# A change to a kernel

A Trainium2 kernel in raw Bass. Each change is traced through the code before it is run; then its result is given, and at the end why.

## The inputs

From the reference program:

~~~python
kernel_name = 'mk_recurrent_d1_jaxref_r4_e9a0b2'
~~~

The reference program's inputs, by name, type and shape:

~~~text
L0_attn_x: float32 [4, 1024, 256]
L0_attn_W_in: float32 [8, 1024, 256]
L0_attn_conv_w: float32 [8, 512, 4]
L0_attn_conv_b: float32 [8, 512]
L0_attn_W_x: float32 [8, 48, 512]
L0_attn_W_dt: float32 [8, 512, 16]
L0_attn_b_dt: float32 [8, 512]
L0_attn_A_log: float32 [8, 512, 16]
L0_attn_D_par: float32 [8, 512]
L0_attn_W_out: float32 [8, 256, 512]
L0_ffn_Wr: float32 [256, 8]
L0_ffn_W1: float32 [8, 256, 1024]
L0_ffn_b1: float32 [8, 1024]
L0_ffn_W2: float32 [8, 1024, 256]
L0_ffn_b2: float32 [8, 256]
~~~

## The kernel

This version passes the check below. Parts that the changes do not touch are left out, as marked.

~~~python
from contextlib import ExitStack
import numpy as np
# ... lines 3 to 8 stand in the diff
P = 128
LAYERS, BATCH, SEQ, D = 8, 4, 1024, 256
INNER, STATES, TAPS, RANK = 512, 16, 4, 16
TOK = BATCH * SEQ
T = 512
TC = T // P
CB = INNER // P
DB = D // P
HALVES = SEQ // T
ITERS = LAYERS * BATCH
UPL = BATCH * HALVES
# ... lines 20 to 25 stand in the diff
ON_GPSIMD = [2, 5, 7, 10, 13]
ON_VECTOR = [n for n in range(STATES) if n not in ON_GPSIMD]
NV, NG = len(ON_VECTOR), len(ON_GPSIMD)
COL_A = 0
COL_W = COL_A + CB * STATES
COL_CB = COL_W + CB * TAPS
COL_DT = COL_CB + CB
# ... lines 33 to 36 left out
FRONT_BANKS = 3
assert FRONT % FRONT_BANKS == 0
FRONT_ACT, FRONT_VEC = FRONT - CB, CB
BACK = CB + DB
SCAN_0 = CB
DBU_0 = 2 * CB
HT_0 = 2 * TC
BACK_0 = BACK * UPL
def act_reads(U, item):
# ... lines 46 to 113 stand in the diff
        sem = lambda name: ctx.enter_context(nc.semaphore(name))
        w_in_sb = sb("w_in_sb", [P, DB, 2 * INNER])
        w_x_sb = sb("w_x_sb", [P, CB, RANK + 2 * STATES])
        w_dt_sb = sb("w_dt_sb", [RANK, INNER])
        w_out_sb = sb("w_out_sb", [P, CB, D])
        params = sb("params", [P, LAYERS, NPAR])
        cur = [sb(f"cur{h}", [P, NPAR]) for h in range(2)]
        u = [sb(f"u{h}", [P, CB, T]) for h in range(2)]
        zs = [sb(f"zs{h}", [P, CB, T]) for h in range(2)]
# ... lines 123 to 126 left out
        alive = sb("alive", [P, T])
# ... lines 128 to 145 left out
        ps_b = ctx.enter_context(nc.psum_tensor("ps_b", [P, 2, T], F32))
        ps_s = ctx.enter_context(nc.psum_tensor("ps_s", [P, 2, INNER], F32))
        ps_f = ctx.enter_context(nc.psum_tensor("ps_f", [P, FRONT_BANKS, 512], F32))
        ps_k = ctx.enter_context(nc.psum_tensor("ps_k", [P, 512], F32))
        par_in, par_set = sem("par_in"), sem("par_set")
        w_in_in, w_x_in, w_out_in = sem("w_in_in"), sem("w_x_in"), sem("w_out_in")
        front_ready, front_act, front_vec = sem("front_ready"), sem("front_act"), sem("front_vec")
        halo_set, xpad_set, conv_step, conv_done = sem("halo_set"), sem("xpad_set"), sem("conv_step"), sem("conv_done")
        th_set, u_done = sem("th_set"), sem("u_done")
        exp_done, log_done, soft_step = sem("exp_done"), sem("log_done"), sem("soft_step")
        delta_done = sem("delta_done")
        over_part = sem("over_part")
        over_set, over_counted, over_read, dead_set = sem("over_set"), sem("over_counted"), sem("over_read"), sem("dead_set")
        alive_set, alive_out, xm_set = sem("alive_set"), sem("alive_out"), sem("xm_set")
        par_exp, pool_waited = sem("par_exp"), sem("pool_waited")
        cur_set, duB_done, duB_turned, decay_done = sem("cur_set"), sem("duB_done"), sem("duB_turned"), sem("decay_done")
        scanned, state_turned, carried = sem("scanned"), sem("state_turned"), sem("carried")
        yv_added, prod_done, yg_added, y_done = sem("yv_added"), sem("prod_done"), sem("yg_added"), sem("y_done")
        back_ready, back_read, gated_done = sem("back_ready"), sem("back_read"), sem("gated_done")
        block = ctx.enter_context(nc.Block())
# ... lines 166 to 172 left out
        def _(sp):
            sp.dma_start(params[:], par).then_inc(par_in, 16)
            def store_alive(U, h, it):
                sp.wait_ge(alive_set, U + 1)
                sp.dma_start(alive_dram[:, bass.ds((it % BATCH) * SEQ + h * T, T)], alive[0:1, :]).then_inc(alive_out, 16)
            def load_in(layer):
                sp.dma_start(w_in_sb[:], w_in[:, :, bass.ds(layer * 2 * INNER, 2 * INNER)]).then_inc(w_in_in, 16)
            def load_x(layer):
                sp.dma_start(w_x_sb[:], w_x[:, :, bass.ds(layer * (RANK + 2 * STATES), RANK + 2 * STATES)]).then_inc(w_x_in, 16)
                sp.dma_start(w_dt_sb[:], w_dt[:, bass.ds(layer * INNER, INNER)]).then_inc(w_x_in, 16)
            def load_out(layer):
                sp.dma_start(w_out_sb[:], w_out[:, :, bass.ds(layer * D, D)]).then_inc(w_out_in, 16)
            def stores(layer):
                for b in range(BATCH):
                    for h in range(HALVES):
                        store_alive((layer * BATCH + b) * HALVES + h, h, b)
            load_in(0)
            load_x(0)
            load_out(0)
            with sp.Fori(1, LAYERS) as layer:
                stores(layer - 1)
                sp.wait_ge(front_ready, (layer * UPL - 1) * FRONT + Z_IN + CB)
                load_in(layer)
                sp.wait_ge(front_ready, (layer * UPL - 1) * FRONT + DT_IN + CB)
                load_x(layer)
                sp.wait_ge(back_ready, layer * UPL * BACK)
                load_out(layer)
            stores(LAYERS - 1)
            sp.wait_ge(alive_out, 16 * LAYERS * UPL)
        @block.gpsimd
        def _(pool):
            def wait_counted(semaphore, count):
                pool.wait_ge(semaphore, count)
                pool.sem_inc(pool_waited, 1)
            def unit(U, h, it, more):
                for n in range(STATES + 2):
                    if n < STATES:
                        for t in range(TC):
                            if n == 0:
                                wait_counted(front_act, act_reads(U, DU_T + t))
                            if t == 0:
                                wait_counted(duB_turned, U * STATES * CB + CB * n + CB)
                            nc.gpsimd.tensor_scalar(duB[n % 2][:, t, :], duT[:, t, :],
                                                    bc[h][:, t * 2 * STATES + n:t * 2 * STATES + n + 1], 1.0,
                                                    ALU.mult, ALU.mult).then_inc(duB_done, 1)
                    if n - 2 in ON_GPSIMD[1:]:
                        g = ON_GPSIMD.index(n - 2)
                        for t in range(TC):
                            pool.wait_ge(prod_done, U * TC * NG + TC * g + t + 1)
                            if g > 1:
                                pool.wait_ge(yg_added, U * TC * (NG - 1) + TC * (g - 2) + t + 1)
                            nc.gpsimd.tensor_tensor(yg[:, t, :], yg[:, t, :], prod[:, t % 2, :], ALU.add).then_inc(yg_added, 1)
            units(pool, unit)
        @block.scalar
        def _(act):
# ... lines 228 to 244 left out
            def relu_abs(U, h, j):
                bias = cur[h][:, COL_DT + j:COL_DT + j + 1]
# ... lines 247 to 291 left out
            def unit(U, h, it, more):
                for n in range(STATES + 1):
                    if n < STATES:
                        for j in range(CB):
# ... lines 296 to 299 left out
                            nc.scalar.activation(decay[:, j, :], delta[h][:, j, :], ACT.Exp,
                                                 scale=cur[h][:, a:a + 1]).then_inc(decay_done, 1)
# ... lines 302 to 502 left out
        def _(pe):
            def bank(U, item):
                before = item - FRONT_BANKS
# ... lines 506 to 512 left out
            def count_over(U, h):
                pe.wait_ge(over_set, U + 1)
                pe.wait_ge(back_read, BACK_0 + BACK * U - (BACK if h == 1 else 2 * BACK))
                for k in range(DB):
                    last = nc.tensor.matmul(ps_k[:], ones_mat[:], xm[:, k, :], start=(k == 0), stop=(k == DB - 1))
                last.then_inc(over_counted, 1)
            def in_proj(U, h, it, item):
# ... lines 520 to 523 left out
                for k in range(DB):
                    last = nc.tensor.matmul(out, w_in_sb[:, k, item * P:(item + 1) * P],
                                            xm[:, k, :], start=(k == 0), stop=(k == DB - 1))
                last.then_inc(front_ready, 1)
            def dt_raw_proj(U, h, it):
# ... lines 529 to 531 left out
                for k in range(CB):
                    last = nc.tensor.matmul(out[0:RANK, :], w_x_sb[:, k, 0:RANK], u[h][:, k, :],
                                            start=(k == 0), stop=(k == CB - 1))
                last.then_inc(front_ready, 1)
            def bc_proj(U, h):
                out = bank(U, BC_IN)
                for t in range(TC):
                    for k in range(CB):
                        last = nc.tensor.matmul(out[:, t * 2 * STATES:(t + 1) * 2 * STATES],
# ... lines 541 to 547 left out
            def turn_du(U, t):
                pe.wait_ge(delta_done, U + 2)
                out = bank(U, DU_T + t)
                for j in range(CB):
                    last = nc.tensor.transpose(out[:, j * P:(j + 1) * P], du[:, j, t * P:(t + 1) * P], ident[:])
# ... lines 553 to 568 left out
            def turn_duB(U, n, j):
# ... lines 570 to 572 left out
                for t in range(TC):
                    last = nc.tensor.transpose(ps_b[:, j % 2, t * P:(t + 1) * P], duB[n % 2][:, t, j * P:(j + 1) * P], ident[:])
                last.then_inc(duB_turned, 1)
            def turn_state(U, n, t):
# ... lines 577 to 585 left out
                for j in range(CB):
                    last = nc.tensor.transpose(ps_s[:, t % 2, j * P:(j + 1) * P], state[n % 2][:, j, t * P:(t + 1) * P], ident[:])
                last.then_inc(state_turned, 1)
            def turn_y(U, j, counts):
                pe.wait_ge(y_done, TC * U + 2 * TC)
                if j == 0:
                    pe.wait_ge(over_read, counts)
                pe.wait_ge(back_read, BACK_0 + BACK * U + j)
                for t in range(TC):
                    last = nc.tensor.transpose(ps_k[:, t * P:(t + 1) * P], yv[:, t, j * P:(j + 1) * P], ident[:])
                last.then_inc(back_ready, 1)
            def out_proj(U, it, k):
# ... lines 598 to 600 left out
                for j in range(CB):
                    last = nc.tensor.matmul(ps_k[:], w_out_sb[:, j, k * P:(k + 1) * P], gated[:, j, :],
                                            start=(j == 0), stop=(j == CB - 1))
                last.then_inc(back_ready, 1)
            def unit(U, h, it, more):
# ... lines 606 to 629 left out
                if h == 1:
                    for j in range(CB):
                        turn_y(U, j, U + 2 if more else U + 1)
                    for k in range(DB):
                        out_proj(U, it, k)
            pe.sem_inc(duB_turned, DBU_0)
            pe.sem_inc(state_turned, HT_0)
            count_over(0, 0)
            for n in range(STATES + 1):
# ... lines 639 to 696 stand in the diff
                sp.dma_start(xt[s % 2][:], x_v[s]).then_inc(x_in[s % 2], 16)
                if s:
                    sp.wait_ge(final, s)
                    sp.dma_start(out_v[s - 1], gate[(s - 1) % 2][:]).then_inc(stored[(s - 1) % 2], 16)
            sp.wait_ge(final, STEPS)
            sp.dma_start(out_v[STEPS - 1], gate[(STEPS - 1) % 2][:]).then_inc(stored[(STEPS - 1) % 2], 16)
            for i in range(2):
# ... lines 704 to 747 stand in the diff
                    for k in range(DB):
                        c = (i % 2) * D + k * P
                        last = nc.tensor.transpose(ps_h[:, (s % 2) * 2 + i // 2, c:c + P],
                                                   clean[s % 2][:, k, i * P:(i + 1) * P], ident[:])
# ... lines 752 to 815 stand in the diff
                    dve.wait_ge(cleaned, s)
                nc.vector.tensor_tensor(valid[:], src, src, ALU.is_equal)
# ... lines 818 to 824 stand in the diff
                if s + 1 < STEPS:
                    clean_up(s + 1)
                dve.wait_ge(s_turned, s + 1)
                dve.wait_ge(gate_set, TC * (s + 1))
                flat = lambda a: a[:].rearrange("p i d -> p (i d)")
# ... lines 830 to 847 stand in the diff
    a = {name.removeprefix("L0_"): np.asarray(v) for name, v in inputs.items()}
    def blocks(w, n):
        w = w.reshape(w.shape[:-2] + (n, P, w.shape[-1]))
        w = w[None] if w.ndim == 3 else w
        return np.ascontiguousarray(w.transpose(2, 1, 0, 3).reshape(P, n, -1))
    by_channel = lambda v: v.reshape(LAYERS, CB, P, -1).transpose(2, 0, 1, 3).reshape(P, LAYERS, -1)
    arrays = {
        "x": a["attn_x"].reshape(TOK, D),
        "w_in": blocks(a["attn_W_in"].transpose(0, 2, 1), DB),
        "w_x": blocks(a["attn_W_x"].transpose(0, 2, 1), CB),
        "w_dt": a["attn_W_dt"].transpose(2, 0, 1).reshape(RANK, LAYERS * INNER),
        "w_out": blocks(a["attn_W_out"].transpose(0, 2, 1), CB),
        "par": np.concatenate([by_channel(a["attn_" + n]) for n in ("A_log", "conv_w", "conv_b", "b_dt", "D_par")], axis=2),
        "wr": blocks(a["ffn_Wr"], DB),
        "w1": blocks(a["ffn_W1"], DB),
        "b1": a["ffn_b1"].reshape(EXPERTS * FB, P).T,
        "w2": blocks(a["ffn_W2"], FB),
        "b2": a["ffn_b2"].reshape(1, EXPERTS * D),
    }
# ... lines 867 to 873 stand in the diff
    got = run_bass_kernel_spmd(nc, [arrays], core_ids=[0])
    return got.results[0]["out"].reshape(BATCH, SEQ, D)
~~~

## The check

Each version is built for the chip and then run in the instruction-level simulator with its race detector on. The run must end, and the outputs must be finite and agree with the reference within bounds. A version can fail by a data race, a semaphore race, a deadlock, NaN or inf, wrong values, a read of memory that it has not written, or a refusal by the build. The simulator fills memory that was never written with NaN and refuses most reads of bytes that still belong to an earlier tile. The race detector takes semaphore waits and drains, with what follows from them, as order. Queue order serves between TensorE's matmuls and transposes, except in the row-tile case below; on another engine it does not order a compute instruction's write after an earlier compute instruction's read, whatever the distance. It also counts as data races, when nothing orders them, two engines on one PSUM bank and 32-partition quadrant, reads included; two matmuls from different row tiles of one tiling mode into one bank and quadrant; and two Pool instructions in which different Q7 cores both read or both write the same 16 partitions, the cores being counted from each operand's start partition. A wait on an engine's compute instruction covers its earlier compute instructions. Most reads of SBUF or PSUM bytes last written under another tensor's name are refused, padding included.

## Change 1, to the kernel above

~~~diff
--- before.py
+++ after.py
@@ -3,6 +3,7 @@
 import concourse.bass as bass
 from concourse import mybir
 F32 = mybir.dt.float32
+I32 = mybir.dt.int32
 ALU = mybir.AluOpType
 ACT = mybir.ActivationFunctionType
 AX_X = mybir.AxisListType.X
@@ -20,6 +21,8 @@
 EXPERTS, FF = 8, 1024
 FB = FF // P
 NTILE = TOK // P
+BLOCKS = (TOK + EXPERTS * (P - 1)) // P
+CONSTS = 4 + EXPERTS + NTILE + BLOCKS
 EPS = 1e-5
 FLT_MAX = float(np.finfo(np.float32).max)
 LIMIT = 1e7
@@ -46,68 +49,315 @@
     return FRONT_ACT * (U + 1) + item + 1 - (CB if item >= Z_IN + CB else 0)
 def vec_reads(U, j):
     return FRONT_VEC * (U + 1) + j + 1
-def normalise(nc, x, xn_dram, xres, ident):
+def experts(nc, x, xs_dram, ys_dram, wr, w1, b1, w2, b2, xres, ident, slot, pmax):
     with ExitStack() as ctx:
-        sb = lambda name, shape: ctx.enter_context(nc.sbuf_tensor(name, shape, F32))
+        sb = lambda name, shape, dt=F32: ctx.enter_context(nc.sbuf_tensor(name, shape, dt))
         sem = lambda name: ctx.enter_context(nc.semaphore(name))
-        xt = sb("ln_x", [P, NTILE, D])
-        stats = sb("ln_stats", [P, NTILE, nc.vector.BN_STATS_DIM])
-        mv = sb("ln_mv", [P, NTILE, 2])
-        std = sb("ln_std", [P, NTILE])
-        rstd = sb("ln_rstd", [P, NTILE])
-        eps = sb("ln_eps", [P, 1])
-        ps = ctx.enter_context(nc.psum_tensor("ln_ps", [P, 4, 512], F32))
-        x_in, id_set, stats_done, mv_done = sem("x_in"), sem("id_set"), sem("stats_done"), sem("mv_done")
-        eps_set, std_done, rstd_done = sem("eps_set"), sem("std_done"), sem("rstd_done")
-        xn_done, turned, kept, xn_out = sem("xn_done"), sem("turned"), sem("kept"), sem("xn_out")
-        block = ctx.enter_context(nc.Block())
-        @block.sync
-        def _(sp):
-            sp.dma_start(xt[:], x.rearrange("(i p) d -> p i d", p=P)).then_inc(x_in, 16)
-            sp.wait_ge(kept, NTILE)
-            sp.dma_start(xn_dram, xres[:]).then_inc(xn_out, 16)
-            sp.wait_ge(xn_out, 16)
-        @block.gpsimd
-        def _(pool):
-            nc.gpsimd.memset(ident[:], 0.0).then_inc(id_set, 1)
-            pool.wait_ge(id_set, 1)
-            nc.gpsimd.affine_select(out=ident[:], in_=ident[:], compare_op=ALU.not_equal, fill=1.0,
-                                    base=0, pattern=[[-1, P]], channel_multiplier=1).then_inc(id_set, 1)
-        @block.vector
-        def _(dve):
-            nc.vector.memset(eps[:], EPS).then_inc(eps_set, 1)
-            dve.wait_ge(x_in, 16)
-            for i in range(NTILE):
-                nc.vector.bn_stats(stats[:, i, :], xt[:, i, :]).then_inc(stats_done, 1)
-            for i in range(NTILE):
-                dve.wait_ge(stats_done, i + 1)
-                nc.vector.bn_aggr(mv[:, i, :], stats[:, i, :]).then_inc(mv_done, 1)
-            dve.wait_ge(std_done, 1)
-            nc.vector.reciprocal(rstd[:], std[:]).then_inc(rstd_done, 1)
-            dve.wait_ge(rstd_done, 1)
-            for i in range(NTILE):
-                nc.vector.tensor_scalar(xt[:, i, :], xt[:, i, :], mv[:, i, 0:1], rstd[:, i:i + 1],
-                                        ALU.subtract, ALU.mult).then_inc(xn_done, 1)
-        @block.scalar
-        def _(act):
-            act.wait_ge(eps_set, 1)
-            act.wait_ge(mv_done, NTILE)
-            nc.scalar.activation(std[:], mv[:, :, 1], ACT.Sqrt, bias=eps[:, 0:1]).then_inc(std_done, 1)
-            for i in range(NTILE):
-                act.wait_ge(turned, i + 1)
-                nc.scalar.activation(xres[:, :, i * P:(i + 1) * P],
-                                     ps[:, i % 4, 0:D].rearrange("p (k t) -> p k t", k=DB),
-                                     ACT.Copy).then_inc(kept, 1)
-        @block.tensor
-        def _(pe):
-            pe.wait_ge(id_set, 2)
-            for i in range(NTILE):
-                pe.wait_ge(xn_done, i + 1)
-                if i >= 4:
-                    pe.wait_ge(kept, i - 3)
-                for k in range(DB):
-                    last = nc.tensor.transpose(ps[:, i % 4, k * P:(k + 1) * P], xt[:, i, k * P:(k + 1) * P], ident[:])
-                last.then_inc(turned, 1)
+        w1_sb = sb("w1_sb", [P, EXPERTS, DB, FF])
+        w2_sb = sb("w2_sb", [P, EXPERTS, FB, D])
+        b1_sb = sb("b1_sb", [P, EXPERTS * FB])
+        b2_sb = sb("b2_sb", [1, EXPERTS * D])
+        wr_sb = sb("wr_sb", [P, DB, EXPERTS])
+        block_of = sb("block_of", [P, BLOCKS], I32)
+        ones_row = sb("ones_row", [1, P])
+        x_in, id_set, early_in, late_in = sem("x_in"), sem("id_set"), sem("early_in"), sem("late_in")
+        small_in, moved = sem("small_in"), sem("moved")
+        xt = w2_sb[:, EXPERTS // 2:].rearrange("p e f d -> p (e f d)").rearrange("p (i d) -> p i d", d=D)
+        with ExitStack() as inner:
+            sb = lambda name, shape, dt=F32: inner.enter_context(nc.sbuf_tensor(name, shape, dt))
+            sem = lambda name: inner.enter_context(nc.semaphore(name))
+            stats = sb("ln_stats", [P, NTILE, nc.vector.BN_STATS_DIM])
+            mv = sb("ln_mv", [P, NTILE, 2])
+            std = sb("ln_std", [P, NTILE])
+            rstd = sb("ln_rstd", [P, NTILE])
+            eps = sb("ln_eps", [P, 1])
+            before = sb("before", [P, P])
+            ones = sb("ones", [P, P])
+            step = sb("step", [P, EXPERTS, NTILE])
+            block_no = sb("block_no", [P, BLOCKS, EXPERTS])
+            order = sb("order", [P, NTILE, EXPERTS])
+            prob = sb("prob", [P, NTILE, EXPERTS])
+            mark = sb("mark", [P, NTILE, EXPERTS])
+            chosen = sb("chosen", [P, EXPERTS, NTILE])
+            best = sb("best", [P, NTILE])
+            total = sb("total", [P, NTILE])
+            upto = sb("upto", [P, EXPERTS, NTILE])
+            place = sb("place", [P, EXPERTS, NTILE])
+            over = sb("over", [P, EXPERTS, NTILE])
+            blocks = sb("blocks", [P, EXPERTS])
+            ends = sb("ends", [P, EXPERTS])
+            starts = sb("starts", [P, EXPERTS])
+            past = sb("past", [P, BLOCKS, EXPERTS])
+            of_block = sb("of_block", [P, BLOCKS])
+            ps = inner.enter_context(nc.psum_tensor("ln_ps", [P, 4, 512], F32))
+            ps_r = inner.enter_context(nc.psum_tensor("ps_r", [P, 512], F32))
+            ps_w = inner.enter_context(nc.psum_tensor("ps_w", [P, 512], F32))
+            ps_n = inner.enter_context(nc.psum_tensor("ps_n", [P, 512], F32))
+            stats_done, mv_done, eps_set, std_done, rstd_done = sem("stats_done"), sem("mv_done"), sem("eps_set"), sem("std_done"), sem("rstd_done")
+            xn_done, turned, kept = sem("xn_done"), sem("turned"), sem("kept")
+            const_set, routed, rs, rexp = sem("const_set"), sem("routed"), sem("rs"), sem("rexp")
+            chosen_set, ranked, ds, slot_set = sem("chosen_set"), sem("ranked"), sem("ds"), sem("slot_set")
+            block = inner.enter_context(nc.Block())
+            @block.sync
+            def _(sp):
+                sp.dma_start(xt, x.rearrange("(i p) d -> p i d", p=P)).then_inc(x_in, 16)
+                sp.dma_start(wr_sb[:], wr).then_inc(small_in, 16)
+                sp.dma_start(b1_sb[:], b1).then_inc(small_in, 16)
+                sp.dma_start(b2_sb[:], b2).then_inc(small_in, 16)
+                for e in range(EXPERTS):
+                    sp.dma_start(w1_sb[:, e], w1[:, :, e * FF:(e + 1) * FF]).then_inc(early_in, 16)
+                for e in range(EXPERTS // 2):
+                    sp.dma_start(w2_sb[:, e], w2[:, :, e * D:(e + 1) * D]).then_inc(early_in, 16)
+            @block.gpsimd
+            def _(pool):
+                nc.gpsimd.memset(ident[:], 0.0).then_inc(id_set, 1)
+                nc.gpsimd.memset(before[:], 1.0).then_inc(const_set, 1)
+                nc.gpsimd.memset(ones[:], 1.0).then_inc(const_set, 1)
+                nc.gpsimd.memset(ones_row[:], 1.0).then_inc(const_set, 1)
+                pool.wait_ge(id_set, 1)
+                nc.gpsimd.affine_select(out=ident[:], in_=ident[:], compare_op=ALU.not_equal, fill=1.0,
+                                        base=0, pattern=[[-1, P]], channel_multiplier=1).then_inc(id_set, 1)
+                pool.wait_ge(const_set, 1)
+                nc.gpsimd.affine_select(out=before[:], in_=before[:], compare_op=ALU.is_gt, fill=0.0,
+                                        base=0, pattern=[[1, P]], channel_multiplier=-1).then_inc(const_set, 1)
+                for e in range(EXPERTS):
+                    nc.gpsimd.memset(order[:, :, e:e + 1], float(EXPERTS - e)).then_inc(const_set, 1)
+                for i in range(NTILE):
+                    nc.gpsimd.memset(step[:, :, i:i + 1], float(i * P)).then_inc(const_set, 1)
+                for b in range(BLOCKS):
+                    nc.gpsimd.memset(block_no[:, b, :], float(b)).then_inc(const_set, 1)
+                pool.wait_ge(slot_set, 1)
+                for i in range(NTILE):
+                    nc.gpsimd.indirect_dma_start(out=xs_dram, out_offset=bass.IndirectOffsetOnAxis(slot[:, i:i + 1], 0),
+                                                 in_=xt[:, i, :], in_offset=None).then_inc(moved, 16)
+            @block.vector
+            def _(dve):
+                nc.vector.memset(eps[:], EPS).then_inc(eps_set, 1)
+                dve.wait_ge(x_in, 16)
+                for i in range(NTILE):
+                    nc.vector.bn_stats(stats[:, i, :], xt[:, i, :]).then_inc(stats_done, 1)
+                for i in range(NTILE):
+                    dve.wait_ge(stats_done, i + 1)
+                    nc.vector.bn_aggr(mv[:, i, :], stats[:, i, :]).then_inc(mv_done, 1)
+                dve.wait_ge(std_done, 1)
+                nc.vector.reciprocal(rstd[:], std[:]).then_inc(rstd_done, 1)
+                dve.wait_ge(rstd_done, 1)
+                for i in range(NTILE):
+                    nc.vector.tensor_scalar(xt[:, i, :], xt[:, i, :], mv[:, i, 0:1], rstd[:, i:i + 1],
+                                            ALU.subtract, ALU.mult).then_inc(xn_done, 1)
+                logits = ps_r[:, 0:NTILE * EXPERTS].rearrange("p (i e) -> p i e", e=EXPERTS)
+                per_token = lambda a: a[:].unsqueeze(2).to_broadcast([P, NTILE, EXPERTS])
+                dve.wait_ge(routed, 1)
+                nc.vector.tensor_reduce(best[:], logits, AX_X, ALU.max).then_inc(rs, 1)
+                dve.wait_ge(rs, 1)
+                nc.vector.tensor_tensor(prob[:], logits, per_token(best), ALU.subtract).then_inc(rs, 1)
+                dve.wait_ge(rexp, 1)
+                nc.vector.tensor_reduce(total[:], prob[:], AX_X, ALU.add).then_inc(rs, 1)
+                dve.wait_ge(rs, 3)
+                nc.vector.reciprocal(total[:], total[:]).then_inc(rs, 1)
+                dve.wait_ge(rs, 4)
+                nc.vector.tensor_tensor(prob[:], prob[:], per_token(total), ALU.mult).then_inc(rs, 1)
+                dve.wait_ge(rs, 5)
+                nc.vector.tensor_reduce(pmax[:], prob[:], AX_X, ALU.max).then_inc(rs, 1)
+                dve.wait_ge(rs, 6)
+                nc.vector.tensor_tensor(mark[:], prob[:], per_token(pmax), ALU.is_ge).then_inc(rs, 1)
+                dve.wait_ge(rs, 7)
+                dve.wait_ge(const_set, CONSTS)
+                nc.vector.tensor_tensor(mark[:], mark[:], order[:], ALU.mult).then_inc(rs, 1)
+                dve.wait_ge(rs, 8)
+                nc.vector.tensor_reduce(best[:], mark[:], AX_X, ALU.max).then_inc(rs, 1)
+                dve.wait_ge(rs, 9)
+                nc.vector.tensor_tensor(chosen[:].rearrange("p e i -> p i e"), mark[:], per_token(best),
+                                        ALU.is_equal).then_inc(chosen_set, 1)
+                counts = ps_n[:, 0:EXPERTS * NTILE].rearrange("p (e i) -> p e i", e=EXPERTS)
+                ranks = ps_w[:, 0:EXPERTS * NTILE].rearrange("p (e i) -> p e i", e=EXPERTS)
+                per_expert = lambda a: a.unsqueeze(2).to_broadcast([P, EXPERTS, NTILE])
+                dve.wait_ge(ranked, 2)
+                for e in range(EXPERTS):
+                    nc.vector.tensor_tensor_scan(upto[:, e, :], ones[:, 0:NTILE], ps_n[:, e * NTILE:(e + 1) * NTILE],
+                                                 0.0, ALU.mult, ALU.add).then_inc(ds, 1)
+                dve.wait_ge(ds, EXPERTS)
+                nc.vector.tensor_tensor(over[:], step[:], per_expert(upto[:, :, NTILE - 1]), ALU.is_lt).then_inc(ds, 1)
+                nc.vector.tensor_tensor(place[:], upto[:], counts, ALU.subtract).then_inc(ds, 1)
+                dve.wait_ge(ds, EXPERTS + 2)
+                nc.vector.tensor_reduce(blocks[:], over[:], AX_X, ALU.add).then_inc(ds, 1)
+                nc.vector.tensor_tensor(place[:], place[:], ranks, ALU.add).then_inc(ds, 1)
+                dve.wait_ge(ds, EXPERTS + 4)
+                nc.vector.tensor_tensor_scan(ends[:], ones[:, 0:EXPERTS], blocks[:], 0.0, ALU.mult, ALU.add).then_inc(ds, 1)
+                dve.wait_ge(ds, EXPERTS + 5)
+                nc.vector.tensor_tensor(starts[:], ends[:], blocks[:], ALU.subtract).then_inc(ds, 1)
+                nc.vector.tensor_tensor(past[:], block_no[:], ends[:].unsqueeze(1).to_broadcast([P, BLOCKS, EXPERTS]), ALU.is_ge).then_inc(ds, 1)
+                dve.wait_ge(ds, EXPERTS + 7)
+                nc.vector.tensor_reduce(of_block[:], past[:], AX_X, ALU.add).then_inc(ds, 1)
+                nc.vector.scalar_tensor_tensor(place[:], per_expert(starts[:]), float(P), place[:], ALU.mult, ALU.add).then_inc(ds, 1)
+                dve.wait_ge(ds, EXPERTS + 9)
+                nc.vector.tensor_tensor(place[:], place[:], chosen[:], ALU.mult).then_inc(ds, 1)
+                nc.vector.tensor_scalar(block_of[:], of_block[:], float(EXPERTS - 1), None, ALU.min).then_inc(ds, 1)
+                dve.wait_ge(ds, EXPERTS + 11)
+                nc.vector.tensor_reduce(total[:], place[:].rearrange("p e i -> p i e"), AX_X, ALU.add).then_inc(ds, 1)
+                dve.wait_ge(ds, EXPERTS + 12)
+                nc.vector.tensor_copy(slot[:], total[:]).then_inc(slot_set, 1)
+            @block.scalar
+            def _(act):
+                act.wait_ge(eps_set, 1)
+                act.wait_ge(mv_done, NTILE)
+                nc.scalar.activation(std[:], mv[:, :, 1], ACT.Sqrt, bias=eps[:, 0:1]).then_inc(std_done, 1)
+                for i in range(NTILE):
+                    act.wait_ge(turned, i + 1)
+                    nc.scalar.activation(xres[:, :, i * P:(i + 1) * P],
+                                         ps[:, i % 4, 0:D].rearrange("p (k t) -> p k t", k=DB),
+                                         ACT.Copy).then_inc(kept, 1)
+                act.wait_ge(rs, 2)
+                nc.scalar.activation(prob[:], prob[:], ACT.Exp).then_inc(rexp, 1)
+            @block.tensor
+            def _(pe):
+                def logits(i):
+                    pe.wait_ge(kept, i + 1)
+                    for k in range(DB):
+                        last = nc.tensor.matmul(ps_r[:, i * EXPERTS:(i + 1) * EXPERTS], xres[:, k, i * P:(i + 1) * P],
+                                                wr_sb[:, k, :], start=(k == 0), stop=(k == DB - 1))
+                    return last
+                pe.wait_ge(id_set, 2)
+                pe.wait_ge(small_in, 48)
+                for i in range(NTILE):
+                    pe.wait_ge(xn_done, i + 1)
+                    if i >= 4:
+                        pe.wait_ge(kept, i - 3)
+                    for k in range(DB):
+                        last = nc.tensor.transpose(ps[:, i % 4, k * P:(k + 1) * P], xt[:, i, k * P:(k + 1) * P], ident[:])
+                    last.then_inc(turned, 1)
+                    if i >= 4:
+                        logits(i - 4)
+                for i in range(NTILE - 4, NTILE):
+                    last = logits(i)
+                last.then_inc(routed, 1)
+                pe.wait_ge(chosen_set, 1)
+                pe.wait_ge(const_set, CONSTS)
+                flat = chosen[:].rearrange("p e i -> p (e i)")
+                nc.tensor.matmul(ps_n[:, 0:EXPERTS * NTILE], ones[:], flat, start=True, stop=True).then_inc(ranked, 1)
+                nc.tensor.matmul(ps_w[:, 0:EXPERTS * NTILE], before[:], flat, start=True, stop=True).then_inc(ranked, 1)
+        with ExitStack() as inner:
+            sb = lambda name, shape, dt=F32: inner.enter_context(nc.sbuf_tensor(name, shape, dt))
+            sem = lambda name: inner.enter_context(nc.semaphore(name))
+            xb = sb("xb", [P, 4, D])
+            xT = sb("xT", [P, 2, DB, P])
+            raw = sb("raw", [P, FF])
+            hid = sb("hid", [P, 2, FB, P])
+            yb = sb("yb", [P, 4, D])
+            ps_x = inner.enter_context(nc.psum_tensor("ps_x", [P, 512], F32))
+            ps_h = inner.enter_context(nc.psum_tensor("ps_h", [P, 2, 512], F32))
+            ps_t = inner.enter_context(nc.psum_tensor("ps_t", [P, FB, P], F32))
+            ps_o = inner.enter_context(nc.psum_tensor("ps_o", [P, 2, 512], F32))
+            xb_in, yb_out = [sem(f"xb_in{k}") for k in range(4)], [sem(f"yb_out{k}") for k in range(4)]
+            x_turned, xT_set, up_ready, raw_set = sem("x_turned"), sem("xT_set"), sem("up_ready"), sem("raw_set")
+            raw_turned, hid_set, down_ready, yb_set = sem("raw_turned"), sem("hid_set"), sem("down_ready"), sem("yb_set")
+            block = inner.enter_context(nc.Block())
+            @block.sync
+            def _(sp):
+                sp.wait_ge(moved, 16 * NTILE)
+                def load(b):
+                    if b >= 4:
+                        sp.wait_ge(x_turned, b - 3)
+                    sp.dma_start(xb[:, b % 4, :], xs_dram[b * P:(b + 1) * P, :]).then_inc(xb_in[b % 4], 16)
+                for b in range(3):
+                    load(b)
+                for e in range(EXPERTS // 2, EXPERTS):
+                    sp.dma_start(w2_sb[:, e], w2[:, :, e * D:(e + 1) * D]).then_inc(late_in, 16)
+                for b in range(BLOCKS):
+                    if b + 3 < BLOCKS:
+                        load(b + 3)
+                    sp.wait_ge(yb_set, b + 1)
+                    sp.dma_start(ys_dram[b * P:(b + 1) * P, :], yb[:, b % 4, :]).then_inc(yb_out[b % 4], 16)
+                for k in range(4):
+                    sp.wait_ge(yb_out[k], 16 * len(range(k, BLOCKS, 4)))
+            @block.tensor
+            def _(pe):
+                def turn_x(b):
+                    pe.wait_ge(xb_in[b % 4], 16 * (b // 4) + 16)
+                    if b >= 2:
+                        pe.wait_ge(xT_set, b - 1)
+                    for k in range(DB):
+                        c = (b % 2) * D + k * P
+                        last = nc.tensor.transpose(ps_x[:, c:c + P], xb[:, b % 4, k * P:(k + 1) * P], ident[:])
+                    last.then_inc(x_turned, 1)
+                def up(b, e):
+                    pe.wait_ge(xT_set, b + 1)
+                    if b:
+                        pe.wait_ge(raw_set, 2 * b)
+                    for c in range(2):
+                        for k in range(DB):
+                            last = nc.tensor.matmul(ps_h[:, c, :], xT[:, b % 2, k, :],
+                                                    w1_sb[:, bass.ds(e, 1), k, c * 512:(c + 1) * 512].rearrange("p a f -> p (a f)"),
+                                                    start=(k == 0), stop=(k == DB - 1))
+                        last.then_inc(up_ready, 1)
+                def turn_raw(b):
+                    if b:
+                        pe.wait_ge(hid_set, FB * b)
+                    for f in range(FB):
+                        if f % 4 == 0:
+                            pe.wait_ge(raw_set, 2 * b + f // 4 + 1)
+                        last = nc.tensor.transpose(ps_t[:, f, :], raw[:, f * P:(f + 1) * P], ident[:])
+                    last.then_inc(raw_turned, 1)
+                def down(b, e):
+                    if b >= 2:
+                        pe.wait_ge(yb_set, b - 1)
+                    for f in range(FB):
+                        pe.wait_ge(hid_set, FB * b + f + 1)
+                        nc.tensor.matmul(ps_o[:, b % 2, 0:D], hid[:, b % 2, f, :],
+                                         w2_sb[:, bass.ds(e, 1), f, :].rearrange("p a d -> p (a d)"), start=(f == 0), stop=False)
+                    nc.tensor.matmul(ps_o[:, b % 2, 0:D], ones_row[:], b2_sb[:, bass.ds(e * D, D)],
+                                     start=False, stop=True).then_inc(down_ready, 1)
+                turn_x(0)
+                pe.wait_ge(early_in, 16 * (EXPERTS + EXPERTS // 2))
+                e_up = None
+                for b in range(BLOCKS + 1):
+                    e_down = e_up
+                    if b < BLOCKS:
+                        e_up = nc.tensor.value_load(block_of[0:1, b:b + 1], min_val=0, max_val=EXPERTS - 1)
+                        up(b, e_up)
+                        if b + 1 < BLOCKS:
+                            turn_x(b + 1)
+                    if b == 1:
+                        pe.wait_ge(late_in, 16 * (EXPERTS - EXPERTS // 2))
+                    if b:
+                        down(b - 1, e_down)
+                    if b < BLOCKS:
+                        turn_raw(b)
+            @block.scalar
+            def _(act):
+                act.wait_ge(small_in, 48)
+                for b in range(BLOCKS):
+                    e = nc.scalar.value_load(block_of[0:1, b:b + 1], min_val=0, max_val=EXPERTS - 1)
+                    act.wait_ge(raw_turned, b + 1)
+                    if b >= 2:
+                        act.wait_ge(down_ready, b - 1)
+                    for f in range(FB):
+                        nc.scalar.activation(hid[:, b % 2, f, :], ps_t[:, f, :], ACT.Gelu,
+                                             bias=b1_sb[:, bass.ds(e * FB + f, 1)]).then_inc(hid_set, 1)
+            @block.vector
+            def _(dve):
+                def keep_x(b):
+                    dve.wait_ge(x_turned, b + 1)
+                    if b >= 2:
+                        dve.wait_ge(up_ready, 2 * (b - 1))
+                    nc.vector.tensor_copy(xT[:, b % 2].rearrange("p k t -> p (k t)"), ps_x[:, (b % 2) * D:(b % 2 + 1) * D]).then_inc(xT_set, 1)
+                def keep_y(b):
+                    dve.wait_ge(down_ready, b + 1)
+                    if b >= 4:
+                        dve.wait_ge(yb_out[b % 4], 16 * (b // 4))
+                    nc.vector.tensor_copy(yb[:, b % 4, :], ps_o[:, b % 2, 0:D]).then_inc(yb_set, 1)
+                keep_x(0)
+                for b in range(BLOCKS):
+                    for c in range(2):
+                        dve.wait_ge(up_ready, 2 * b + c + 1)
+                        if b and c == 0:
+                            dve.wait_ge(raw_turned, b)
+                        nc.vector.tensor_copy(raw[:, c * 512:(c + 1) * 512], ps_h[:, c, :]).then_inc(raw_set, 1)
+                    if b + 1 < BLOCKS:
+                        keep_x(b + 1)
+                    if b:
+                        keep_y(b - 1)
+                keep_y(BLOCKS - 1)
 def mamba(nc, w_in, w_x, w_dt, w_out, par, xres, ident, alive_dram):
     with ExitStack() as ctx:
         sb = lambda name, shape: ctx.enter_context(nc.sbuf_tensor(name, shape, F32))
@@ -639,58 +889,28 @@
                 for part in range(2):
                     front(0, 0, n, 0, part)
             units(pe, unit)
-def experts(nc, x, xn_dram, alive_dram, wr, w1, b1, w2, b2, xres, ident, out):
+def finish(nc, x, ys_dram, alive_dram, slot, pmax, xres, ident, out):
     with ExitStack() as ctx:
-        sb = lambda name, shape: ctx.enter_context(nc.sbuf_tensor(name, shape, F32))
+        sb = lambda name, shape, dt=F32: ctx.enter_context(nc.sbuf_tensor(name, shape, dt))
         sem = lambda name: ctx.enter_context(nc.semaphore(name))
         STEPS = TOK // T
-        HB, OB = 4, 4
-        xn = sb("xn", [P, DB, TOK])
-        wr_sb = sb("wr_sb", [P, DB, EXPERTS])
-        w1_sb = [sb(f"w1_{e}", [P, DB, FF]) for e in range(2)]
-        w2_sb = [sb(f"w2_{e}", [P, FB, D]) for e in range(2)]
-        b1_sb = sb("b1_sb", [P, EXPERTS * FB])
-        b2_sb = sb("b2_sb", [1, EXPERTS * D])
-        ones = sb("ones", [1, P])
-        hid = sb("hid", [P, FB, T])
-        acc = sb("acc", [P, NTILE, D])
-        route = [sb(f"route{i}", [P, NTILE, EXPERTS]) for i in range(2)]
-        order = sb("order", [P, NTILE, EXPERTS])
-        chosen = sb("chosen", [P, NTILE, EXPERTS])
-        best = sb("best", [P, NTILE])
-        total = sb("total", [P, NTILE])
-        pmax = sb("pmax", [P, NTILE])
         alive_row = sb("alive_row", [NTILE, P])
-        alive = sb("alive_t", [P, NTILE])
         xt = [sb(f"xt{i}", [P, TC, D]) for i in range(2)]
+        yt = sb("yt", [P, NTILE, D])
         clean = [sb(f"clean{i}", [P, DB, T]) for i in range(2)]
         valid = sb("valid", [P, DB, T])
         gate = [sb(f"gate{i}", [P, TC, D]) for i in range(2)]
-        ps_h = ctx.enter_context(nc.psum_tensor("ps_h", [P, HB, T], F32))
-        ps_o = ctx.enter_context(nc.psum_tensor("ps_o", [P, OB, 512], F32))
-        small_in, xn_in, w_in, x_in, stored = sem("small_in"), sem("xn_in"), [sem("w0_in"), sem("w1_in")], [sem("x0_in"), sem("x1_in")], [sem("stored0"), sem("stored1")]
-        ones_set, acc_set, order_set, routed, rs, rexp = sem("ones_set"), sem("acc_set"), sem("order_set"), sem("routed"), sem("rs"), sem("rexp")
-        hid_ready, hid_set, out_ready, acc_added = sem("hid_ready"), sem("hid_set"), sem("out_ready"), sem("acc_added")
+        ps_a = ctx.enter_context(nc.psum_tensor("ps_a", [P, 512], F32))
+        ps_h = ctx.enter_context(nc.psum_tensor("ps_f4", [P, 4, T], F32))
+        row_in, fetched, x_in, stored = sem("row_in"), sem("fetched"), [sem("x0_in"), sem("x1_in")], [sem("stored0"), sem("stored1")]
+        row_turned, scaled = sem("row_turned"), sem("scaled")
         cleaned, cstep, s_turned, gate_set, final = sem("cleaned"), sem("cstep"), sem("s_turned"), sem("gate_set"), sem("final")
         block = ctx.enter_context(nc.Block())
         x_v = x.rearrange("(s i p) d -> s p i d", i=TC, p=P)
         out_v = out.rearrange("(s i p) d -> s p i d", i=TC, p=P)
         @block.sync
         def _(sp):
-            sp.dma_start(xn[:], xn_dram).then_inc(xn_in, 16)
-            sp.dma_start(wr_sb[:], wr).then_inc(small_in, 16)
-            sp.dma_start(alive_row[:], alive_dram.rearrange("a (i p) -> (a i) p", p=P)).then_inc(small_in, 16)
-            sp.dma_start(b1_sb[:], b1).then_inc(small_in, 16)
-            sp.dma_start(b2_sb[:], b2).then_inc(small_in, 16)
-            def load(pair, e):
-                sp.dma_start(w1_sb[e][:], w1[:, :, bass.ds((2 * pair + e) * FF, FF)]).then_inc(w_in[e], 16)
-                sp.dma_start(w2_sb[e][:], w2[:, :, bass.ds((2 * pair + e) * D, D)]).then_inc(w_in[e], 16)
-            load(0, 0)
-            load(0, 1)
-            with sp.Fori(1, EXPERTS // 2) as pair:
-                for e in range(2):
-                    sp.wait_ge(out_ready, (2 * pair + e - 1) * STEPS * TC)
-                    load(pair, e)
+            sp.dma_start(alive_row[:], alive_dram.rearrange("a (i p) -> (a i) p", p=P)).then_inc(row_in, 16)
             for s in range(STEPS):
                 if s >= 2:
                     sp.wait_ge(final, s - 1)
@@ -704,44 +924,15 @@
                 sp.wait_ge(stored[i], 16 * STEPS // 2)
         @block.gpsimd
         def _(pool):
-            nc.gpsimd.memset(ones[:], 1.0).then_inc(ones_set, 1)
-            nc.gpsimd.memset(acc[:], 0.0).then_inc(acc_set, 1)
-            for e in range(EXPERTS):
-                nc.gpsimd.memset(order[:, :, e:e + 1], float(EXPERTS - e)).then_inc(order_set, 1)
+            for i in range(NTILE):
+                nc.gpsimd.indirect_dma_start(out=yt[:, i, :], out_offset=None, in_=ys_dram,
+                                             in_offset=bass.IndirectOffsetOnAxis(slot[:, i:i + 1], 0)).then_inc(fetched, 16)
         @block.tensor
         def _(pe):
-            pe.wait_ge(xn_in, 16)
-            pe.wait_ge(small_in, 64)
-            pe.wait_ge(ones_set, 1)
-            for i in range(NTILE):
-                for k in range(DB):
-                    last = nc.tensor.matmul(ps_o[:, 0, i * EXPERTS:(i + 1) * EXPERTS], xn[:, k, i * P:(i + 1) * P],
-                                            wr_sb[:, k, :], start=(k == 0), stop=(k == DB - 1))
-            last = nc.tensor.transpose(ps_o[:, 1, 0:NTILE], alive_row[:], ident[0:NTILE, 0:NTILE])
-            last.then_inc(routed, 1)
-            pe.wait_ge(rs, 1)
-            with pe.Fori(0, EXPERTS // 2) as pair:
-                for e in range(2):
-                    with pe.Fori(0, STEPS) as s:
-                        pe.wait_ge(w_in[e], 32 * pair + 32)
-                        g = (2 * pair + e) * STEPS + s
-                        for f in range(FB):
-                            pe.wait_ge(hid_set, FB * g + f + 1)
-                            for k in range(DB):
-                                last = nc.tensor.matmul(ps_h[:, f % HB, :], w1_sb[e][:, k, f * P:(f + 1) * P],
-                                                        xn[:, k, bass.ds(s * T, T)], start=(k == 0), stop=(k == DB - 1))
-                            last.then_inc(hid_ready, 1)
-                        pe.wait_ge(hid_set, FB * g + FB + HB)
-                        for i in range(TC):
-                            pe.wait_ge(acc_added, TC * g + i + 1 + ACC_0 - OB)
-                            for f in range(FB):
-                                nc.tensor.matmul(ps_o[:, i, 0:D], hid[:, f, i * P:(i + 1) * P], w2_sb[e][:, f, :],
-                                                 start=(f == 0), stop=False)
-                            nc.tensor.matmul(ps_o[:, i, 0:D], ones[:], b2_sb[:, bass.ds((2 * pair + e) * D, D)],
-                                             start=False, stop=True).then_inc(out_ready, 1)
+            pe.wait_ge(row_in, 16)
+            nc.tensor.transpose(ps_a[:, 0:NTILE], alive_row[:], ident[0:NTILE, 0:NTILE]).then_inc(row_turned, 1)
             for s in range(STEPS):
                 pe.wait_ge(cleaned, s + 1)
-                pe.wait_ge(hid_set, FB * EXPERTS * STEPS + HB)
                 if s >= 2:
                     pe.wait_ge(final, s - 1)
                 for i in range(TC):
@@ -752,64 +943,18 @@
                 last.then_inc(s_turned, 1)
         @block.scalar
         def _(act):
-            act.wait_ge(rs, 1)
-            nc.scalar.activation(route[0][:], route[0][:], ACT.Exp).then_inc(rexp, 1)
-            act.wait_ge(small_in, 64)
-            act.sem_inc(hid_set, HB)
-            with act.Fori(0, EXPERTS) as e:
-                with act.Fori(0, STEPS) as s:
-                    for f in range(FB):
-                        act.wait_ge(hid_ready, (e * STEPS + s) * FB + f + 1)
-                        nc.scalar.activation(hid[:, f, :], ps_h[:, f % HB, :], ACT.Gelu,
-                                             bias=b1_sb[:, bass.ds(e * FB + f, 1)]).then_inc(hid_set, 1)
-            act.wait_ge(acc_added, ACC_0 + EXPERTS * NTILE)
-            act.wait_ge(rs, ROUTE_STEPS)
+            act.wait_ge(scaled, 1)
             for s in range(STEPS):
                 if s >= 2:
                     act.wait_ge(stored[s % 2], 16 * (s // 2))
                 for i in range(TC):
                     t = s * TC + i
-                    nc.scalar.activation(gate[s % 2][:, i, :], acc[:, t, :], ACT.Silu, scale=pmax[:, t:t + 1]).then_inc(gate_set, 1)
+                    act.wait_ge(fetched, 16 * NTILE)
+                    nc.scalar.activation(gate[s % 2][:, i, :], yt[:, t, :], ACT.Silu, scale=pmax[:, t:t + 1]).then_inc(gate_set, 1)
         @block.vector
         def _(dve):
-            over = lambda a: a[:].unsqueeze(2).to_broadcast([P, NTILE, EXPERTS])
-            logits = ps_o[:, 0, 0:NTILE * EXPERTS].rearrange("p (i e) -> p i e", e=EXPERTS)
-            dve.wait_ge(routed, 1)
-            nc.vector.tensor_copy(alive[:], ps_o[:, 1, 0:NTILE])
-            nc.vector.tensor_reduce(best[:], logits, AX_X, ALU.max).then_inc(cstep, 1)
-            dve.wait_ge(cstep, 1)
-            nc.vector.tensor_tensor(route[0][:], logits, over(best), ALU.subtract).then_inc(rs, 1)
-            dve.wait_ge(rexp, 1)
-            nc.vector.tensor_reduce(total[:], route[0][:], AX_X, ALU.add).then_inc(rs, 1)
-            dve.wait_ge(rs, 2)
-            nc.vector.reciprocal(total[:], total[:]).then_inc(rs, 1)
-            dve.wait_ge(rs, 3)
-            nc.vector.tensor_tensor(route[0][:], route[0][:], over(total), ALU.mult).then_inc(rs, 1)
-            dve.wait_ge(rs, 4)
-            nc.vector.tensor_reduce(pmax[:], route[0][:], AX_X, ALU.max).then_inc(rs, 1)
-            dve.wait_ge(rs, 5)
-            nc.vector.tensor_tensor(route[1][:], route[0][:], over(pmax), ALU.is_ge).then_inc(rs, 1)
-            dve.wait_ge(rs, 6)
-            dve.wait_ge(order_set, EXPERTS)
-            nc.vector.tensor_tensor(route[1][:], route[1][:], order[:], ALU.mult).then_inc(rs, 1)
-            dve.wait_ge(rs, 7)
-            nc.vector.tensor_reduce(best[:], route[1][:], AX_X, ALU.max).then_inc(rs, 1)
-            dve.wait_ge(rs, 8)
-            nc.vector.tensor_tensor(chosen[:], route[1][:], over(best), ALU.is_equal).then_inc(rs, 1)
-            dve.wait_ge(small_in, 64)
-            nc.vector.tensor_tensor(pmax[:], pmax[:], alive[:], ALU.mult).then_inc(rs, 1)
-            dve.wait_ge(rs, ROUTE_STEPS)
-            dve.wait_ge(acc_set, 1)
-            dve.sem_inc(acc_added, ACC_0)
-            with dve.Fori(0, EXPERTS) as e:
-                with dve.Fori(0, STEPS) as s:
-                    for i in range(TC):
-                        a = acc[:, bass.ds(s * TC + i, 1), :].rearrange("p a d -> p (a d)")
-                        dve.wait_ge(out_ready, (e * STEPS + s) * TC + i + 1)
-                        dve.wait_ge(acc_added, (e * STEPS + s) * TC + i + 1)
-                        nc.vector.scalar_tensor_tensor(
-                            a, ps_o[:, i, 0:D], chosen[:, bass.ds(s * TC + i, 1), bass.ds(e, 1)].rearrange("p a e -> p (a e)"),
-                            a, ALU.mult, ALU.add).then_inc(acc_added, 1)
+            dve.wait_ge(row_turned, 1)
+            nc.vector.tensor_tensor(pmax[:], pmax[:], ps_a[:, 0:NTILE], ALU.mult).then_inc(scaled, 1)
             def clean_up(s):
                 src = xres[:, :, s * T:(s + 1) * T]
                 if s:
@@ -818,7 +963,7 @@
                 if s >= 2:
                     dve.wait_ge(s_turned, s - 1)
                 nc.vector.tensor_scalar(clean[s % 2][:], src, -FLT_MAX, FLT_MAX, ALU.max, ALU.min).then_inc(cstep, 1)
-                dve.wait_ge(cstep, s + 2 + max(s - 1, 0))
+                dve.wait_ge(cstep, s + 1 + max(s - 1, 0))
                 nc.vector.tensor_tensor(clean[s % 2][:], clean[s % 2][:], valid[:], ALU.mult).then_inc(cleaned, 1)
             clean_up(0)
             for s in range(STEPS):
@@ -830,18 +975,18 @@
                 nc.vector.tensor_tensor(flat(gate[s % 2]), flat(gate[s % 2]),
                                         ps_h[:, (s % 2) * 2:(s % 2) * 2 + 2, :].rearrange("p b c -> p (b c)"),
                                         ALU.mult).then_inc(cstep, 1)
-                dve.wait_ge(cstep, min(s + 2, STEPS) + s + 2)
+                dve.wait_ge(cstep, min(s + 2, STEPS) + s + 1)
                 dve.wait_ge(x_in[s % 2], 16 * (s // 2 + 1))
                 nc.vector.tensor_tensor(gate[s % 2][:], gate[s % 2][:], xt[s % 2][:], ALU.add).then_inc(final, 1)
-ACC_0 = NTILE
-ROUTE_STEPS = 10
-def program(nc, x, w_in, w_x, w_dt, w_out, par, wr, w1, b1, w2, b2, xn_dram, alive_dram, out):
+def program(nc, x, w_in, w_x, w_dt, w_out, par, wr, w1, b1, w2, b2, xs_dram, ys_dram, alive_dram, out):
     with ExitStack() as ctx:
         xres = ctx.enter_context(nc.sbuf_tensor("xres", [P, DB, TOK], F32))
         ident = ctx.enter_context(nc.sbuf_tensor("ident", [P, P], F32))
-        normalise(nc, x, xn_dram, xres, ident)
+        slot = ctx.enter_context(nc.sbuf_tensor("slot", [P, NTILE], I32))
+        pmax = ctx.enter_context(nc.sbuf_tensor("pmax", [P, NTILE], F32))
+        experts(nc, x, xs_dram, ys_dram, wr, w1, b1, w2, b2, xres, ident, slot, pmax)
         mamba(nc, w_in, w_x, w_dt, w_out, par, xres, ident, alive_dram)
-        experts(nc, x, xn_dram, alive_dram, wr, w1, b1, w2, b2, xres, ident, out)
+        finish(nc, x, ys_dram, alive_dram, slot, pmax, xres, ident, out)
 def kernel(**inputs):
     import concourse.bacc as bacc
     from concourse.bass_utils import run_bass_kernel_spmd
@@ -867,7 +1012,8 @@
     arrays = {name: np.ascontiguousarray(v) for name, v in arrays.items()}
     nc = bacc.Bacc("TRN2", target_bir_lowering=False, num_devices=1)
     args = [nc.dram_tensor(name, v.shape, F32, kind="ExternalInput").ap() for name, v in arrays.items()]
-    args.append(nc.dram_tensor("xn_dram", (P, DB, TOK), F32, kind="Internal").ap())
+    args.append(nc.dram_tensor("xs_dram", (BLOCKS * P, D), F32, kind="Internal").ap())
+    args.append(nc.dram_tensor("ys_dram", (BLOCKS * P, D), F32, kind="Internal").ap())
     args.append(nc.dram_tensor("alive_dram", (1, TOK), F32, kind="Internal").ap())
     args.append(nc.dram_tensor("out", (TOK, D), F32, kind="ExternalOutput").ap())
     program(nc, *args)
~~~

### Trace

1. The diff, in order.
 - Constants: `I32`, `BLOCKS`, `CONSTS`.
 - `normalise` becomes `experts`. Phase one does layer norm, routing, slot computation and a scatter to `xs_dram`. Phase two runs one expert on each 128-row block and stores to `ys_dram`.
 - The old `experts` becomes `finish`: a gather by `slot`, scaling by `pmax` times alive, and the gate. Its weight loops, accumulators and their waits go.
 - `cstep` counts drop by one.
 - `program` adds `slot` and `pmax`. `kernel` swaps `xn_dram` for `xs_dram` and `ys_dram`, both `kind="Internal"`.

2. Constants. `BLOCKS` = (4096 + 8*127)//128 = 5112//128 = 39, so each new DRAM tensor has 4992 rows. `CONSTS` = 4+8+32+39 = 83. Pool increments `const_set` for three memsets, one `affine_select`, 8 for `order`, 32 for `step` and 39 for `block_no`, also 83.

3. Space, per partition, in phase two. Outer tensors: xres 32768, ident 512, slot and pmax 256, w1 65536, w2 65536, b1 256, b2 8192, wr 64, block_of 156, ones_row 512, total 173788. Inner: xb 4096, xT 2048, raw 4096, hid 8192, yb 4096, total 22528. The sum is 196316 bytes, below the roughly 208 KiB the Trainium skill gives as usable. PSUM takes 7 banks in phase one (4+1+1+1), 7 in phase two (1+2+2+2) and 5 in `finish`. `mamba` grows by 256 bytes outside; its full total is not printed.

4. Does the alias `xt` clash with weight loads? It covers w2 experts 4..7: 4*8*256 = 8192 elements = 32*256. Phase one loads only `range(EXPERTS // 2)`. The late loads follow `sp.wait_ge(moved, 16 * NTILE)`. `moved` follows `slot_set`, which follows `ranked`, and PE issues those matmuls after its transposes of `xt`. The reuse is ordered.

5. Routing on Vector. `rs` rises 1 to 9, each dependent step preceded by its count; ACT's Exp waits `rs` 2 and Vector waits `rexp`. Is `chosen` visible to the later multiply? PE waits `chosen_set` before `ranked`, and Vector waits `ranked` 2, so yes. `ds` goes 8 scans, 10, 12, 13, 15, 17, 18, and the waits EXPERTS, +2, +4, +5, +7, +9, +11, +12 match. Every instruction with a PSUM input has just one.

6. Slot arithmetic. `before[p,j]` is 1 for j > p, so `ps_w` holds exclusive ranks. `upto - counts` adds earlier tiles. `over` counts i with 128*i < count, which is ceil(count/128). `starts*128 + place` is unique per token. `of_block` counts ends <= b, capped at 7. The values and dynamic indices are in range.

7. Phase two, PE against Vector on `ps_x`, a single bank holding both halves. Can `turn_x(b+1)` write while `keep_x(b)` reads? `turn_x` only waits `xT_set` b, which leaves `keep_x(b)` open. But PE first runs `up(b)` with `pe.wait_ge(xT_set, b + 1)`, so `keep_x(b)` has finished. For b=0: `turn_x(0)`, `up(0)` waits 1, then `turn_x(1)`. No conflict.

8. Other phase-two buffers.
 - `ps_h`: `up(b)` waits `raw_set` 2b; the banks are announced separately by `up_ready`.
 - `ps_t`: PE waits `hid_set` 8b, ACT waits `raw_turned` b+1.
 - `ps_o`: `down(b)` waits `yb_set` b-1, which is `keep_y(b-2)`.
 - `raw` waits `raw_turned` b; `hid` waits `down_ready` b-1; `xT` waits `up_ready` 2(b-1).
 - `xb` loads wait `x_turned` b-3 and `yb` waits `yb_out`, one semaphore per slot, which is the form the DMA guidance of the Trainium skill asks for.

9. Deadlock? At b=1 PE runs `up(1)`, `turn_x(2)`, waits `late_in`, `down(0)`, `turn_raw(1)`. Loads 0..2 and the late weights are issued before SP first waits `yb_set`. At trip b SP has issued load b+3, while `keep_y(b)` needs only `keep_x(b+2)`. At b=38 no `turn_x` remains; trip 39 runs `down(38)`, and `keep_y(38)` ends it. The queues progress.

10. Who writes `xs_dram` before it is read? The only writers are the 32 scatters with `out_offset=bass.IndirectOffsetOnAxis(slot[:, i:i + 1], 0)`, each 128 rows: 4096 distinct rows. The readers are `sp.dma_start(xb[:, b % 4, :], xs_dram[b * P:(b + 1) * P, :])` for all b in 0..38, 4992 rows. Whatever the routing, 896 rows are read that nothing wrote. No memset of `xs_dram` or `xb` is printed, and the tensor is `Internal`, not an input.

11. Does anything isolate those rows? The final gather picks only used slots. Before that, however, the partly filled block enters `nc.tensor.transpose(ps_x[:, c:c + P], xb[:, b % 4, ...], ident[:])`. The Trainium skill describes a transpose as a matmul with identity; if evaluated as products, a NaN row times zero spoils whole columns of valid tokens. If it only moves data, the NaN still passes through `up`, Gelu and `down` in the padding rows. Either way unwritten bytes are loaded and computed on.

12. Scatter pairs write disjoint rows, so no overlap exists by actual address; how a detector treats indirect targets is not printed.

13. `finish`. After `clean_up(0)` `cstep` is 1 (wait 1); s=0: 2, then 3 (waits 2, 3); s=1: 4, 5 (waits 4, 5); s=7 ends at 8+8 = 16 against min(9,8)+8 = 16. ACT waits `scaled` 1 and `fetched` 16*32. `ps_a` has its own bank, and the removed `hid_set` wait is not missed, since no Gelu in `finish` reads `ps_h`. `ys_dram` stores are waited through `yb_out`, and every gathered row was stored.

14. Weighing. Ordering, counts and space close. The certain fault is the load of 896 never-written rows of `xs_dram`, met in the first partly filled block of phase two, before any output. The forecast is a failure as a read of unwritten memory; NaN on the way is the same fault seen one instruction later. It would pass only if internal DRAM started with finite contents.

Verdict before the run: it reads memory that it has not written, or goes out of bounds (chance of passing: 22 in 100).

### Result

The version produced NaN or inf.

~~~text
NonfiniteError: xs_dram has 23808 nan elements, 72.65625%
~~~

## Trying a fix

Step 10 found this. 23808 at 72.65625% implies 32768 elements, one 128-by-256 block load from `xs_dram`; 23808/256 is 93 rows that no scatter wrote. A repair must write all 39 blocks before the scatters; whichever padding the routing leaves then holds finite zeros.

~~~diff
--- before.py
+++ after.py
@@ -90,4 +90,6 @@
             past = sb("past", [P, BLOCKS, EXPERTS])
             of_block = sb("of_block", [P, BLOCKS])
+            pad_rows = sb("pad_rows", [P, D])
+            pad_set, pad_out = sem("pad_set"), sem("pad_out")
             ps = inner.enter_context(nc.psum_tensor("ln_ps", [P, 4, 512], F32))
             ps_r = inner.enter_context(nc.psum_tensor("ps_r", [P, 512], F32))
@@ -109,7 +111,11 @@
                 for e in range(EXPERTS // 2):
                     sp.dma_start(w2_sb[:, e], w2[:, :, e * D:(e + 1) * D]).then_inc(early_in, 16)
+                sp.wait_ge(pad_set, 1)
+                for b in range(BLOCKS):
+                    sp.dma_start(xs_dram[b * P:(b + 1) * P, :], pad_rows[:]).then_inc(pad_out, 16)
             @block.gpsimd
             def _(pool):
                 nc.gpsimd.memset(ident[:], 0.0).then_inc(id_set, 1)
+                nc.gpsimd.memset(pad_rows[:], 0.0).then_inc(pad_set, 1)
                 nc.gpsimd.memset(before[:], 1.0).then_inc(const_set, 1)
                 nc.gpsimd.memset(ones[:], 1.0).then_inc(const_set, 1)
@@ -128,4 +134,5 @@
                     nc.gpsimd.memset(block_no[:, b, :], float(b)).then_inc(const_set, 1)
                 pool.wait_ge(slot_set, 1)
+                pool.wait_ge(pad_out, 16 * BLOCKS)
                 for i in range(NTILE):
                     nc.gpsimd.indirect_dma_start(out=xs_dram, out_offset=bass.IndirectOffsetOnAxis(slot[:, i:i + 1], 0),
~~~

The 39 zero stores cover all 4992 rows, and Pool waits for `pad_out` 624 before any scatter, so neither write order nor the life of `pad_rows` is open. The tile adds 1024 bytes per partition to phase one, and `const_set` keeps its 83. The remaining risk is a later fault that the NaN hid, such as an ordering slip in `finish`. A pass is likelier than not. Chance of passing: 72 in 100.

The patched version passed the check.

The run confirms that defining every row of `xs_dram` before the scatters cures the fault; the patched version was not run on a chip. The scatters now also wait for all 39 zero stores. Writing all 39 blocks first is one repair and not, as the try says, a must: it is enough that each row a block load reads is written before that load. The detector accepted the 32 indirect scatters. No other printed place needs mending: `ys_dram` is stored in whole blocks before its gather.

## Why change 1 failed

The rule comes from the stated check: memory that was never written holds NaN, and a DMA that reads whole blocks reads the padding too. Before the change `xn_dram` was written whole from `xres` before it was read. On a chip, padding rows of `ys_dram` are never gathered, so leftovers that stay finite up to the transpose of `raw` would do no harm. Leftover NaN or inf bits could spread if the fp32 `nc.tensor.transpose` multiplies by `ident`.

The trace in hindsight. Step 10 decided it, and the cause is the real one.

Step 5 is false at "8 scans, 10, 12, 13, 15, 17, 18": two instructions follow 17, so `ds` reaches 19, then 20, matching the waits `EXPERTS + 11` and `EXPERTS + 12`.

Step 14 is false at "NaN on the way is the same fault seen one instruction later": the message names `xs_dram` itself, so the NaN was reported in the DMA's source, with no later instruction needed.

The result shows that internal DRAM starts as NaN in the simulator. It leaves open step 11's doubt about transposes, which was a guess. On step 12, the patched version keeps the indirect scatters and passes.

To carry over. When a change writes only part of a scratch tensor, as with a scatter into padded blocks, and then reads more of it back, count the rows written against the rows read. Look for a store that defines the rest before the read; where that store also covers the scattered rows, it has to be ordered before the scatter.
